# A change to a kernel

A Trainium2 kernel in raw Bass. Each change is traced through the code before it is run; then its result is given, and at the end why.

## The inputs

From the reference program:

~~~python
kernel_name = 'mk_cond_resid_d2_seqx_r8_66e575'
~~~

The reference program's inputs, by name, type and shape:

~~~text
x: float32 [8, 128, 512]
itok_B_0_15: int32 [8]
itok_Bx16_0_63: int32 [8, 16]
itok_B_207_1644: int32 [8]
L0_cond_weight: float32 [16, 512, 512]
L1_cond_Wq: float32 [4096, 512]
L1_cond_Wk: float32 [1024, 512]
L1_cond_Wv: float32 [1024, 512]
L1_cond_Wo: float32 [512, 4096]
L1_cond_q_norm_w: float32 [128]
L1_cond_k_norm_w: float32 [128]
L1_cond_k_cache: float32 [64, 32, 8, 128]
L1_cond_v_cache: float32 [64, 32, 8, 128]
~~~

## The kernel

This version passes the check below. Parts that the changes do not touch are left out, as marked.

~~~python
from contextlib import ExitStack
import numpy as np
import concourse.bass as bass
from concourse import mybir
F32 = mybir.dt.float32
F32R = mybir.dt.float32r
BF16 = mybir.dt.bfloat16
F16 = mybir.dt.float16
I32 = mybir.dt.int32
ALU = mybir.AluOpType
ACT = mybir.ActivationFunctionType
P = 128
NB = 8
NK = 8
G = 4
HID = 512
D = 128
NT = 4
# ... lines 19 to 21 left out
NU = NB * NK
EPS = 1e-6
WC = 512
NWC = 10
NWS = 13
# ... lines 27 to 40 left out
NA = 12
LAST = NU - 1
# ... lines 43 to 57 left out
def at_period(table, period, slot=None):
    found = []
    for hk in range(NK):
# ... lines 61 to 73 left out
def build(nc, x, xt, lw, wall, kv, ids_lens, table, pages, qkw, consts, iota, out):
    with ExitStack() as ctx:
# ... lines 76 to 85 left out
        acc = sb("acc", [P, NB, HID])
        wh = sb("wh", [P, NWS * WC], F32R)
        wl = sb("wl", [P, NWS * WC], F32R)
# ... lines 89 to 92 left out
        iot = sb("iot", [NB, NT * P], F16)
# ... lines 94 to 100 left out
        qh = sb("qh", [P, 2, G * P], F32R)
        ql = sb("ql", [P, 2, G * P], F32R)
        kh = sb("kh", [P, 2, KEYS], F32R)
        kl = sb("kl", [P, 2, KEYS], F32R)
        vh = sb("vh", [P, 2, NT, D], F32R)
        vl = sb("vl", [P, 2, NT, D], F32R)
        vnh = sb("vnh", [P, 3, D], F32R)
        vnl = sb("vnl", [P, 3, D], F32R)
        pr = sb("pr", [P, 2 * G, KEYS])
        turned = sb("turned", [P, 5, G * P], F16)
        pth = sb("pth", [P, 3, G * P], F32R)
        ptl = sb("ptl", [P, 3, G * P], F32R)
        oh = sb("oh", [P, G * P], F32R)
        ol = sb("ol", [P, G * P], F32R)
# ... lines 115 to 125 left out
        tabb = sb("tabb", [P, NB * NT], I32)
# ... lines 127 to 132 left out
        tabf = sb("tabf", [P, NB * NT])
        kidx = sb("kidx", [P, NB * NT], I32)
# ... lines 135 to 137 left out
        qkw_s = acc[:, NB - 4, 0:2 * D]
# ... lines 139 to 141 left out
        sn = acc[:, NB - 2, :].rearrange("p (b f) -> p b f", b=NB)
        cs = acc[:, NB - 3, :].rearrange("p (b f) -> p b f", b=NB)
# ... lines 144 to 149 left out
        rawv = [raw[:, 2 * HID * n + HID:2 * HID * (n + 1)].rearrange("p (t d) -> p t d", t=NT)
# ... lines 151 to 158 left out
        S = pb("S", [P, 2, 512])
        T = pb("T", [P, 2, 512])
        O = pb("O", [P, 512])
        Q = pb("Q", [P, 512])
        KV = pb("KV", [P, 512])
        Y = pb("Y", [P, 512])
# ... lines 165 to 169 left out
        d_out = sem("d_out")
# ... lines 171 to 185 left out
        p_q, p_kv, p_qt, p_kt, p_s, p_t, p_pv, p_y = (
            sem("p_q"), sem("p_kv"), sem("p_qt"), sem("p_kt"), sem("p_s"), sem("p_t"), sem("p_pv"),
            sem("p_y"))
        a_sqk, a_vn, a_sqq, a_exp, a_kc, a_kn, a_q, a_p, a_o = (
            sem("a_sqk"), sem("a_vn"), sem("a_sqq"), sem("a_exp"), sem("a_kc"), sem("a_kn"),
            sem("a_q"), sem("a_p"), sem("a_o"))
        v_max, v_rc, v_qm1, v_qm2, v_km, v_vn, v_kadd = (
            sem("v_max"), sem("v_rc"), sem("v_qm1"), sem("v_qm2"), sem("v_km"), sem("v_vn"),
            sem("v_kadd"))
        v_kn, v_q, v_p, v_o, v_y = sem("v_kn"), sem("v_q"), sem("v_p"), sem("v_o"), sem("v_y")
        g_vhi, g_vlo, g_kc, g_qadd, g_var, g_rst, g_norm = (
            sem("g_vhi"), sem("g_vlo"), sem("g_kc"), sem("g_qadd"), sem("g_var"), sem("g_rst"),
            sem("g_norm"))
        v_sm, a_f1, v_f2, g_pl = sem("v_sm"), sem("a_f1"), sem("v_f2"), sem("g_pl")
        a_norm, v_norm = sem("a_norm"), sem("v_norm")
        copy = nc.dram_tensor("cache_rows", (2 * NK, NB, NPG, PSZ * D), F32, kind="Internal").ap()
        mask_rows = nc.dram_tensor("mask_rows", (NB, NT * P), BF16, kind="Internal").ap()
        kt_regs = [nc.sync.alloc_register(f"page{j}") for j in range(4)]
        id_reg = nc.sync.alloc_register("id")
        copy_regs = [nc.scalar.alloc_register(f"copied{j}") for j in range(8)]
        def bc(src, n):
            return src.unsqueeze(0).broadcast_to([P, n])
        def slot(u, g):
            return (u % 2) * G + g if u < NA else (G * (u - NA) + g) % RING
        def lower16(u, g):
            return pr[:, slot(u, g), 0:KEYS // 2].bitcast(F16)
        def turned_at(u, t):
# ... lines 213 to 222 stand in the diff
            return 16 * ((u - NA) // 2 + 1)
        def load_kt(e, regs, v, t):
            if v >= 2 and t == 0:
                e.wait_ge(g_kc, v - 1)
            first_page = NPG * v + 4 * t
            e.load(regs, page[0:1, first_page:first_page + 4])
            numbers = [e.snap(r, min_val=0, max_val=63) for r in regs]
            for j in range(4):
                k = 4 * t + j
                e.dma_start(
                    rawk[v % 2][:, k * PSZ:(k + 1) * PSZ],
                    kv[1, bass.ds(numbers[j], 1), :].rearrange("a (p n) -> (a p) n", p=P)
                ).then_inc(d_rawk[v % 2], 16)
        def load_k(e, v):
            hk, b = divmod(v, NB)
            if v < NL + NB:
                e.wait_ge(d_copy[b], 16 * NPG)
# ... lines 240 to 245 left out
        def l0_bank(b):
            return Y[:, :] if b <= 3 else KV[:, :]
        def w_cols(hk, c):
            n = (NWC * hk + c) % NWS
            return slice(n * WC, (n + 1) * WC)
# ... lines 251 to 255 left out
        def x_cols(b):
            return slice(b * P, (b + 1) * P)
# ... lines 258 to 261 left out
        def _(e):
            def load_x(b):
# ... lines 264 to 284 left out
                e.dma_start(acc[:, b, :], x[b]).then_inc(d_x[b % 2], 16)
# ... lines 286 to 300 left out
            def load_v(v):
# ... lines 302 to 304 left out
                e.wait_ge(g_vlo, v - 1 if v <= NA else v)
# ... lines 306 to 308 left out
            def turn_upper(u, g):
                if g == 0:
                    if u == NA:
                        e.wait_ge(l_mm, NB)
                    elif u == NA + 1:
                        e.wait_ge(p_t, 5 * NA)
                    else:
                        e.wait_ge(a_p, 5 * (u - 2) + 5)
# ... lines 317 to 319 left out
            def turn_lower(u, g):
                if g == 0:
                    if u == NA:
                        e.wait_ge(l_mm, NB)
                    elif u >= NA + 2:
# ... lines 325 to 328 left out
            def store(w):
                e.wait_ge(v_y, w + 1)
                e.dma_start(out[w % NB], acc[:, w % NB, :]).then_inc(d_out, 16)
# ... lines 332 to 334 left out
            def load_mask(u):
                if u >= 2:
                    e.wait_ge(v_max, 4 * (u - 1))
                e.dma_start(mask[:, u % 2, 0:NT * P], bc(mask_rows[u % NB], NT * P)
# ... lines 339 to 345 left out
            for t in range(2, NT):
                load_kt(e, kt_regs, 0, t)
            e.wait_ge(c_rows, 1)
            e.dma_start(mask_rows, mask[0:NB, 1, 0:NT * P]).then_inc(d_rows, 16)
# ... lines 350 to 353 left out
            for t in range(1, NT):
# ... lines 355 to 357 left out
            for i in range(0, NA):
                if i + 1 >= 2:
                    load_mask(i + 1)
                if i + 2 < NL:
                    for t in range(NT):
                        load_kt(e, kt_regs, i + 2, t)
                else:
                    load_k(e, i + 2)
                if i + 3 < NB:
                    load_x(i + 3)
                if NL <= i + 2 < NA:
                    load_v(i + 2)
                for b, t in copies_of(i):
                    copy_pages(b, t)
                next_weights(i)
            for i in range(NA, NU + 2):
                if NA <= i - 1 < LAST:
                    turn_upper(i - 1, 2)
                    turn_upper(i - 1, 3)
                    turn_lower(i - 1, 2)
# ... lines 378 to 383 stand in the diff
                    copy_pages(b, t)
                if i < LAST:
                    turn_upper(i, 0)
                if i < NU:
                    load_v(i)
                if i < LAST:
                    turn_lower(i, 0)
# ... lines 391 to 400 stand in the diff
                if t == 0:
                    e.wait_ge(c_kidx, 1)
                    if v >= 2:
                        e.wait_ge(g_vlo, v - 1)
                e.indirect_dma_start(
                    out=rawv[v % 2][:, t, :], out_offset=None,
                    in_=kv.rearrange("c a (r d) -> (c a r) d", d=D),
                    in_offset=bass.IndirectOffsetOnAxis(
                        ap=kidx[:, NT * v + t:NT * v + t + 1], axis=0)
                ).then_inc(d_rawv[v % 2], 16)
            def minus(dst, src, hi):
                return e.tensor_tensor(dst, src, hi.bitcast(F32), ALU.subtract)
            def split_w(period, place):
                for hk, c in at_period(LO_POOL, period, place):
                    e.wait_ge(w_hi[c], hk + 1)
                    minus(wl[:, w_cols(hk, c)], w_raw(hk, c), wh[:, w_cols(hk, c)]
# ... lines 417 to 421 left out
            def p_lo(u, t):
# ... lines 423 to 426 left out
                e.wait_ge(p_pv, i - 2)
                if u == NA and t < 3:
                    e.wait_ge(v_p, 5 * NA)
                e.tensor_scalar(ptl[:, i % 3, :], planes[u % 2][1][:, t, :], 1.0 / PS, 1.0,
                                ALU.mult, ALU.mult).then_inc(g_pl, 1)
            def values_hi(u):
# ... lines 433 to 436 left out
                if u >= 2:
                    e.wait_ge(p_pv, 5 * (u - 1))
                e.tensor_scalar(vh[:, u % 2, :, :], rawv[raw_at(u)], 1.0, 1.0, ALU.mult, ALU.mult
                                ).then_inc(g_vhi, 1)
            def values_lo(u):
                e.wait_ge(g_vhi, u + 1)
                minus(vl[:, u % 2, :, :], rawv[raw_at(u)], vh[:, u % 2, :, :]).then_inc(g_vlo, 1)
            def keys_lo(j):
                e.wait_ge(a_kc, j + 1)
                if j >= 2:
                    e.wait_ge(p_s, 4 * (j - 1))
                minus(kl[:, j % 2, 0:512], rawk[raw_at(j)], kh[:, j % 2, 0:512]).then_inc(g_kc, 1)
            def q_sum(j):
                e.wait_ge(v_qm2, j + 1)
                e.tensor_tensor(m1[:, :, :], m1[:, :, :], m2[:, :, :], ALU.add).then_inc(g_qadd, 1)
            def scales(j):
                s = slice(0, G + 1)
                e.wait_ge(a_sqk, j + 1)
                e.wait_ge(a_sqq, j + 1)
                e.tensor_scalar(var[:, j % 2, s], ssq[:, j % 2, s], 1.0, D * EPS, ALU.mult, ALU.add
# ... lines 457 to 460 left out
            def rope_part(n, part):
                src = sn if part < 2 else cs
                wt, scale = ((qw_s, -1.0), (kw_s, ROOT_D))[n]
                half = slice(64 * (part % 2), 64 * (part % 2) + 64)
                dst = tab[:, 2:NB, 2 * n + (part < 2), half]
                wv = wt[:, half].unsqueeze(1).broadcast_to([P, NB - 2, 64])
                e.wait_ge(c_sin if part < 2 else c_cos, 1)
                e.wait_ge(d_small, 16)
                e.tensor_tensor(dst, src[:, 2:NB, :], wv, ALU.mult).then_inc(c_ropew, 1)
                e.wait_ge(c_ropew, {0: 1, 2: 2, 3: 3}[part])
                e.tensor_scalar(dst, dst, -scale if part == 1 else scale, 1.0, ALU.mult,
# ... lines 472 to 477 left out
            e.memset(mask[:, :, NT * P:KEYS], 0.0).then_inc(c_mask_new, 1)
            e.wait_ge(c_mhalf, 1)
            for t in range(NT):
# ... lines 481 to 512 left out
            for i in range(NA + 1, NU + 1):
                j, w = i + 1, i - 1
                nxt = j < NU
# ... lines 516 to 531 left out
        def _(e):
            def rounded(dst, src):
                return e.activation(dst, src, ACT.Copy)
            def split_chunk(hk, c):
                e.wait_ge(d_w[c], 16 * (hk + 1))
                n = NWC * hk + c - NWS
                if n >= 0:
# ... lines 539 to 542 left out
                    elif oc < 6:
                        e.wait_ge(p_kv, u + 1)
                    else:
                        e.wait_ge(p_y, 4 * u + oc - 6 + 1)
                rounded(wh[:, w_cols(hk, c)], w_raw(hk, c)).then_inc(w_hi[c], 1)
            def split_w(period, place):
                for hk, c in at_period(HI_ACT, period, place):
                    split_chunk(hk, c)
            def l0_hi(b):
                e.wait_ge(l_t, b + 1)
                rounded(xh[:, :, x_cols(b)], Q[:, :].rearrange("p (t n) -> p t n", t=4)
                        ).then_inc(l_hi, 1)
            def p_hi(u, t):
                i = 5 * u + t
                if u < NA:
                    e.wait_ge(p_t, i + 1)
                elif u == LAST:
                    e.wait_ge(p_t, 5 * NA + t + 1)
# ... lines 561 to 570 stand in the diff
            def output_hi(o):
# ... lines 572 to 578 stand in the diff
                else:
                    e.wait_ge(d_k[j % 2], 16 * ((j - NL) // 2 + 1))
                if j >= 2:
                    e.wait_ge(p_s, 4 * (j - 1))
                rounded(kh[:, j % 2, 0:512], rawk[raw_at(j)]).then_inc(a_kc, 1)
            def q_squares(j):
                e.wait_ge(v_qm2, j + 1)
                for r in range(G):
                    part = Q[:, r * D:(r + 1) * D]
                    made = e.activation(part, part, ACT.Square, accum_out=ssq[:, j % 2, r:r + 1])
                made.then_inc(a_sqq, 1)
            def k_squares(j):
                e.wait_ge(p_kv, j + 1)
                e.activation(KV[:, 384:512], KV[:, 0:128], ACT.Square,
                             accum_out=ssq[:, j % 2, 4:5]).then_inc(a_sqk, 1)
            def new_v_hi(j):
                if j >= 3:
                    e.wait_ge(p_pv, 5 * (j - 2))
                rounded(vnh[:, j % 3, :], KV[:, 128:256]).then_inc(a_vn, 1)
# ... lines 598 to 610 left out
            def upper_plane(u, g):
                n = u - NA
                e.wait_ge(v_rc, 2 * (NA + n) + g // 2 + 1)
                if n == 0:
                    e.wait_ge(g_kc, NA)
                    e.wait_ge(g_vlo, NA)
# ... lines 617 to 625 left out
            def q_hi(j):
                e.wait_ge(p_qt, j + 1)
                if j >= 2:
                    e.wait_ge(p_s, 4 * (j - 1))
                rounded(qh[:, j % 2, :], T[:, 1, :]).then_inc(a_q, 1)
            def new_k_hi(j):
                e.wait_ge(p_kt, j + 1)
                rounded(kh[:, j % 2, 512:640], KV[:, 256:384]).then_inc(a_kn, 1)
# ... lines 634 to 642 left out
            for g in range(4):
                e.dma_start(tabb[32 * g:32 * g + 32, :],
                            table[g:g + 1, :].broadcast_to([32, NB * NT])).then_inc(d_tab, 16)
# ... lines 646 to 662 left out
            for i in range(-1, NA + 1):
                j, w, o, lb = i + 1, i - 1, i - 2, i + 2
                real, turn = i >= 0, w >= 0
# ... lines 666 to 670 left out
                if real:
# ... lines 672 to 676 left out
                if turn:
                    p_hi(w, 0)
                    p_hi(w, 1)
# ... lines 680 to 682 left out
                if real:
# ... lines 684 to 689 left out
                if turn:
                    p_hi(w, 2)
# ... lines 692 to 694 left out
                if real:
# ... lines 696 to 700 left out
                if turn:
                    p_hi(w, 3)
                    p_hi(w, 4)
                new_k_hi(j)
                if 1 < lb < NB:
                    l0_hi(lb)
                split_w(i, 1)
                if real:
                    exp(i, 3)
                for place in copied[6:8]:
                    copy_page(*place)
            for i in range(NA + 1, NU + 2):
                j, w, o = i + 1, i - 1, i - 2
                real, nxt, turn = i < NU, j < NU, w < NU
                if nxt:
                    keys_hi(j)
                if w < LAST:
                    upper_plane(w, 2)
                    upper_plane(w, 3)
                if real:
# ... lines 721 to 727 stand in the diff
                    new_v_hi(j)
                if real:
                    exp(i, 1)
                split_w(i, 0)
                if nxt:
                    q_hi(j)
                if i + 2 < NU:
                    load_k(e, i + 2)
                if i < LAST:
# ... lines 737 to 750 stand in the diff
                if turn:
                    p_hi(w, 2)
                if nxt:
                    new_k_hi(j)
                if i < LAST:
                    upper_plane(i, 1)
                if turn:
                    p_hi(w, 3)
                if i < LAST:
                    exp(i, 3)
                split_w(i, 1)
                if turn:
                    p_hi(w, 4)
        @block.vector
        def _(e):
            def minus(dst, src, hi):
                return e.tensor_tensor(dst, src, hi.bitcast(F32), ALU.subtract)
            def split_chunk(hk, c):
                e.wait_ge(w_hi[c], hk + 1)
                minus(wl[:, w_cols(hk, c)], w_raw(hk, c), wh[:, w_cols(hk, c)]
# ... lines 771 to 774 left out
            def rope_part(n, part, rest):
                src = sn if part < 2 else cs
                wt, scale = ((qw_s, -1.0), (kw_s, ROOT_D))[n]
                half = slice(64 * (part % 2), 64 * (part % 2) + 64)
                bs = slice(2, NB) if rest else slice(0, 2)
                e.wait_ge(c_sin if part < 2 else c_cos, 1)
                e.wait_ge(d_small, 16)
                e.scalar_tensor_tensor(
                    out=tab[:, bs, 2 * n + (part < 2), half], in0=src[:, bs, :],
                    scalar=-scale if part == 1 else scale,
                    in1=wt[:, half].unsqueeze(1).broadcast_to([P, NB - 2 if rest else 2, 64]),
                    op0=ALU.mult, op1=ALU.mult).then_inc(c_rope, 1)
            def l0_add(b):
                e.wait_ge(l_mm, b + 1)
                e.wait_ge(d_x[b % 2], 16 * (b // 2 + 1))
                e.tensor_tensor(acc[:, b, :], acc[:, b, :], l0_bank(b), ALU.add
                                ).then_inc(l_add, 1)
            def l0_lo(b):
                e.wait_ge(l_hi, b + 1)
                minus(xl[:, :, x_cols(b)], Q[:, :].rearrange("p (t n) -> p t n", t=4),
                      xh[:, :, x_cols(b)]).then_inc(l_lo, 1)
            def key_rows():
# ... lines 797 to 799 left out
                e.tensor_scalar(kidx[:, :], tabf[:, :], 32.0, rowsb[:, 1:2], ALU.mult, ALU.add
                                ).then_inc(c_kidx, 1)
            def largest(u, g):
                if g == 0:
                    if u == 0:
                        e.wait_ge(c_mask_new, 1)
                    e.wait_ge(d_mask[u % 2], 16 * (u // 2 + 1))
                    e.wait_ge(g_rst, u + 1)
                h = G * (u - NA) + g - RING
                if h >= 0:
                    e.wait_ge(d_t2[h // G % 2][h % G], taken(NA + h // G))
                elif u > NA:
                    e.wait_ge(p_t, 5 * NA)
                elif u >= 2 and g == 0:
                    e.wait_ge(p_t, 5 * (u - 1))
                elif u == 1 and g == 0:
                    e.wait_ge(l_mm, 2)
                elif g == 0:
                    e.wait_ge(c_cos, 1)
                e.wait_ge(p_s, 4 * u + g + 1)
                e.tensor_tensor_reduce(
                    pr[:, slot(u, g), :].rearrange("p (a n) -> p a n", a=2), S[:, :, 0:320],
                    mask[:, u % 2, :].rearrange("p (a n) -> p a n", a=2), rst[:, u % 2, g:g + 1], 3e38,
                    ALU.add, ALU.min, nb[:, u % 2, g:g + 1]).then_inc(v_max, 1)
# ... lines 824 to 826 left out
            def scaled_recip(u, half):
                gs = slice(2 * half, 2 * half + 2)
                e.wait_ge(a_exp, 4 * u + gs.stop)
                e.tensor_scalar(sm[:, u % 2, gs], sm[:, u % 2, gs], 1.0 / PS, None,
                                ALU.mult).then_inc(v_sm, 1)
                e.wait_ge(v_sm, 2 * (u - NA) + half + 1)
                e.reciprocal(rc[:, u % 2, gs], sm[:, u % 2, gs]).then_inc(v_rc, 1)
            def norm_last(g):
                e.wait_ge(v_rc, 2 * LAST + 2)
                e.tensor_scalar(pr[:, slot(LAST, g), :], pr[:, slot(LAST, g), :],
                                rc[:, LAST % 2, g:g + 1], None, ALU.mult).then_inc(v_norm, 1)
            def lower_plane(u, g):
                e.wait_ge(a_f1, G * (u - NA) + g + 1)
                e.scalar_tensor_tensor(
                    out=lower16(u, g), in0=pr[:, slot(u, g), :], scalar=rc[:, u % 2, g:g + 1],
                    in1=upper16[:, g, :], op0=ALU.mult, op1=ALU.subtract).then_inc(v_f2, 1)
# ... lines 843 to 854 stand in the diff
                    e.wait_ge(p_qt, j)
                if j in (0, 2):
                    e.wait_ge(c_rope, 4 if j == 0 else ROPE_DVE)
                if j == 2:
                    e.wait_ge(c_ropep, 3)
                e.tensor_tensor(m1[:, :, :], Q[:, :].rearrange("p (r d) -> p r d", r=G),
                                q_part(j, 0), ALU.mult).then_inc(v_qm1, 1)
                if j >= 1:
                    e.wait_ge(g_qadd, j)
                e.tensor_tensor(m2[:, :, :].rearrange("p r (h f) -> p r h f", h=2)[:, :, ::-1, :],
                                Q[:, :].rearrange("p (r h f) -> p r h f", r=G, h=2),
                                q_part(j, 1).rearrange("p r (h f) -> p r h f", h=2), ALU.mult
                                ).then_inc(v_qm2, 1)
            def k_products(j):
                e.wait_ge(a_vn, j + 1)
                if j >= 1:
# ... lines 871 to 873 left out
                e.tensor_tensor(k1[:, :], KV[:, 0:128], tab[:, j % NB, 2, :], ALU.mult)
                e.tensor_tensor(halves(k2[:, :])[:, ::-1, :], halves(KV[:, 0:128]),
                                halves(tab[:, j % NB, 3, :]), ALU.mult).then_inc(v_km, 1)
            def new_v_lo(j):
                e.wait_ge(a_vn, j + 1)
                if j >= 3:
                    e.wait_ge(p_pv, 5 * (j - 2))
                minus(vnl[:, j % 3, :], KV[:, 128:256], vnh[:, j % 3, :]).then_inc(v_vn, 1)
            def k_sum(j):
                e.wait_ge(g_rst, j + 1)
                e.wait_ge(v_km, j + 1)
                e.tensor_tensor_reduce(k1[:, :], k1[:, :], k2[:, :], rst[:, j % 2, 4:5], 3e38,
                                       ALU.add, ALU.min, kmin[:, :]).then_inc(v_kadd, 1)
            def q_lo(j):
                e.wait_ge(a_q, j + 1)
                minus(ql[:, j % 2, :], T[:, 1, :], qh[:, j % 2, :]).then_inc(v_q, 1)
            def new_k_lo(j):
                e.wait_ge(a_kn, j + 1)
                minus(kl[:, j % 2, 512:640], KV[:, 256:384], kh[:, j % 2, 512:640]
                      ).then_inc(v_kn, 1)
            def add_output(o):
# ... lines 895 to 901 stand in the diff
            e.wait_ge(c_lenc, 1)
            e.wait_ge(d_iota, 16)
            e.tensor_scalar(mask[0:NB, 1, 0:NT * P], iot[:, :], lencf[:, 0:1], MASKED, ALU.is_ge,
                            ALU.mult).then_inc(c_rows, 1)
            e.wait_ge(d_ids, 32)
            e.tensor_copy(ilf[:, :], il[:, :]).then_inc(c_ilf, 1)
            e.wait_ge(c_ilf, 1)
            e.tensor_scalar(posf[:, :], lenf, rowsb[:, 0:1], None, ALU.add).then_inc(c_pos, 1)
            e.wait_ge(c_pos, 1)
            for b in range(NB):
                made = e.tensor_scalar(ang[:, b, :], inv_s, posf[:, b:b + 1], None, ALU.mult)
            made.then_inc(c_ang, 1)
            e.wait_ge(c_ang, 1)
            e.tensor_scalar(rnd, ang, float(1.0 / (2 * np.pi)), MAGIC, ALU.mult, ALU.add
                            ).then_inc(c_ang, 1)
            e.wait_ge(c_ang, 2)
            e.tensor_scalar(rnd, rnd, -MAGIC, None, ALU.add).then_inc(c_ang, 1)
            for i, c in enumerate((TWO_PI_1, TWO_PI_2, TWO_PI_3)):
                e.wait_ge(c_ang, 3 + i)
                e.scalar_tensor_tensor(out=ang, in0=rnd, scalar=-c, in1=ang, op0=ALU.mult,
                                       op1=ALU.add).then_inc(c_ang, 1)
# ... lines 923 to 928 left out
            e.tensor_scalar(rnd, rnd, -1.0, HALF_PI, ALU.mult, ALU.add).then_inc(c_ang, 1)
# ... lines 930 to 936 left out
            for part in range(4):
                rope_part(0, part, 0)
            for part in range(4):
                rope_part(1, part, 0)
            for i in range(-1, NA + 1):
                j, w, o, lb = i + 1, i - 1, i - 2, i + 2
                turn = w >= 0
                if o >= 0:
                    output_lo(o)
                if i >= 0:
                    largest(i, 0)
# ... lines 948 to 950 left out
                if turn:
                    p_lo(w, 0)
                if i >= 0:
                    largest(i, 1)
                if turn:
# ... lines 956 to 961 left out
                if i >= 0:
                    largest(i, 2)
                if turn:
# ... lines 965 to 967 left out
                if 0 <= i < NA:
                    recip(i, slice(0, 3))
                if 1 < lb < NB:
                    l0_add(lb)
                if i >= 0:
                    largest(i, 3)
                if i == NA:
                    lower_plane(i, 0)
                if turn:
# ... lines 977 to 985 left out
                if 0 <= i < NA:
                    recip(i, slice(3, 4))
                elif i == NA:
                    lower_plane(i, 1)
                    scaled_recip(i, 1)
                if i == 0:
                    for part in range(4):
                        rope_part(1, part, 1)
                if o >= 0:
                    add_output(o)
            for i in range(NA + 1, NU + 2):
                j, w, o = i + 1, i - 1, i - 2
                real, nxt, turn = i < NU, j < NU, w < NU
                if real:
                    largest(i, 0)
                if w < LAST:
# ... lines 1002 to 1014 stand in the diff
                split_w(i, 0)
                if nxt:
                    new_v_lo(j)
                    k_products(j)
                if i < LAST:
                    scaled_recip(i, 0)
                elif i == LAST:
                    recip(i, slice(0, 2))
                if real:
                    largest(i, 2)
                if nxt:
                    k_sum(j)
                if i < LAST:
                    lower_plane(i, 0)
                if nxt:
                    q_lo(j)
                if real:
                    largest(i, 3)
                if nxt:
                    new_k_lo(j)
                split_w(i, 1)
                if i < LAST:
                    lower_plane(i, 1)
                elif i == LAST:
# ... lines 1039 to 1045 stand in the diff
        def _(e):
            def three(dst, lh, ll, rh, rl, first, last):
                e.matmul(dst, lh, rh, start=first, stop=False)
                e.matmul(dst, lh, rl, start=False, stop=False)
                return e.matmul(dst, ll, rh, start=False, stop=last)
            def four_turned(dst, tiles):
                for i, tile in enumerate(tiles):
                    made = e.transpose(dst[:, i * P:(i + 1) * P], tile, ident[:, :])
                return made
            def l0_part(b, t):
                xs, ws = l0_in(b)
                if t == 0:
                    e.wait_ge(d_xt[b % 2], 16 * (b // 2 + 1))
                    if b >= 4:
                        e.wait_ge(v_vn, b)
                    elif b >= 1:
                        e.wait_ge(l_add, b)
                if b == 0 or t == 0:
                    e.wait_ge(d_lw[b % 2][t], 16 * (b // 2 + 1))
                made = e.matmul(l0_bank(b), xs[:, t, :], ws[:, t, :], start=(t == 0), stop=(t == 3))
                if t == 3:
                    made.then_inc(l_mm, 1)
# ... lines 1068 to 1070 left out
            def l0_turn(b):
                e.wait_ge(l_add, b + 1)
                if b >= 1:
                    e.wait_ge(a_sqq, b)
                four_turned(Q[:, :], [acc[:, b, t * P:(t + 1) * P] for t in range(4)]
                            ).then_inc(l_t, 1)
            def project_q(v):
# ... lines 1078 to 1081 left out
                if v >= 1:
                    e.wait_ge(a_sqq, v)
                for t in range(4):
                    if b == 0:
                        e.wait_ge(w_lo[t], hk + 1)
                    three(Q[:, :], xh[:, t, x_cols(b)], xl[:, t, x_cols(b)], wh[:, w_cols(hk, t)],
                          wl[:, w_cols(hk, t)], t == 0, t == 3).then_inc(p_q, 1)
            def project_kv(v):
# ... lines 1090 to 1093 left out
                if v >= 1:
                    e.wait_ge(v_kn, v)
                for t in range(4):
                    at = w_cols(hk, 4 + t // 2).start + t % 2 * 256
                    ws = slice(at, at + 256)
                    made = three(KV[:, 0:256], xh[:, t, x_cols(b)], xl[:, t, x_cols(b)], wh[:, ws],
                                 wl[:, ws], t == 0, t == 3)
                made.then_inc(p_kv, 1)
            def scores(u, g):
                qs = slice(g * P, (g + 1) * P)
                def part(l, r, first, last):
                    for a in range(2):
                        made = e.matmul(S[:, a, 0:320], l[:, u % 2, qs],
                                        r[:, u % 2, 320 * a:320 * a + 320], start=first, stop=last)
                    return made
                if g == 0:
                    e.wait_ge(a_q, u + 1)
                    e.wait_ge(a_kn, u + 1)
                if u or g:
                    e.wait_ge(v_max, 4 * u + g)
                part(qh, kh, True, False)
                if g == 0:
                    e.wait_ge(g_kc, u + 1)
                    e.wait_ge(v_kn, u + 1)
                part(qh, kl, False, False)
                if g == 0:
                    e.wait_ge(v_q, u + 1)
                part(ql, kh, False, True).then_inc(p_s, 1)
            def turn_p(u, t):
                if t == 0:
                    e.wait_ge(g_norm, 4 * u + 4)
                if t < 2 and u >= 1:
                    e.wait_ge(v_p, 5 * (u - 1) + 4 + t)
                elif t in (2, 3):
                    e.wait_ge(v_p, 5 * u + t if t == 3 else 5 * u + 1)
                elif t == 4:
                    e.wait_ge(v_q, u + 3)
                four_turned(T[:, T_BANK[t], :], [pr[:, slot(u, g), t * P:(t + 1) * P]
                                                 for g in range(G)]).then_inc(p_t, 1)
            def turn_last(t):
                if t == 0:
                    e.wait_ge(a_norm, 2)
                    e.wait_ge(v_norm, 2)
                elif t == 1:
                    e.wait_ge(v_q, NU)
                elif t == 2:
                    e.wait_ge(v_max, 4 * NU)
                elif t == 4:
                    e.wait_ge(v_p, 5 * NA + 1)
                four_turned(turned_at(LAST, t),
                            [pr[:, slot(LAST, g), t * P:(t + 1) * P] for g in range(G)]
                            ).then_inc(p_t, 1)
            def times_v(u, t):
                i = 5 * u + t
# ... lines 1148 to 1181 stand in the diff
                e.wait_ge(g_qadd, v + 1)
                if v > NA + 1:
                    e.wait_ge(v_q, v)
                    if v == NA + 2:
                        e.wait_ge(v_p, 5 * NA)
                elif v >= 2:
                    e.wait_ge(v_p, 5 * (v - 2) + 2)
                four_turned(T[:, 1, :], [m1[:, r, :] for r in range(G)]).then_inc(p_qt, 1)
            def turn_k(v):
                e.wait_ge(v_kadd, v + 1)
                if 3 <= v < NB - 1:
                    e.wait_ge(l_add, v + 2)
                e.transpose(KV[:, 256:384], k1[:, :], ident[:, :]).then_inc(p_kt, 1)
            e.wait_ge(c_ident, 1)
            for _ in range(N_WARM):
                e.transpose(T[:, 1, 0:P], ident[:, :], ident[:, :])
            l0_product(0)
            l0_turn(0)
            for i in range(-1, NA + 1):
                j, w, o, lb = i + 1, i - 1, i - 2, i + 2
                turn, last = w >= 0, o >= 0
                if i >= 0:
                    scores(i, 0)
                if i == 0:
                    l0_turn(1)
                    scores(0, 1)
                project_q(j)
                if turn:
                    turn_p(w, 0)
                    turn_p(w, 1)
                if i > 0:
                    scores(i, 1)
# ... lines 1214 to 1217 left out
                elif lb == 2:
                    l0_product(2)
                if turn:
                    times_v(w, 0)
                if last:
                    project_o(o, 0)
                if i >= 0:
                    scores(i, 2)
                if turn:
# ... lines 1227 to 1231 left out
                if turn:
                    times_v(w, 1)
                if last:
                    project_o(o, 1)
                if 2 < lb < NB:
                    l0_product(lb)
                if i >= 0:
                    scores(i, 3)
                if turn:
                    turn_p(w, 3)
                    turn_p(w, 4)
                turn_k(j)
                if 1 < lb < NB:
                    l0_turn(lb)
                if turn:
                    times_v(w, 2)
                if last:
                    project_o(o, 2)
                if turn:
                    times_v(w, 3)
                if last:
                    project_o(o, 3)
                if turn:
                    times_v(w, 4)
            for i in range(NA + 1, NU):
                j, w, o = i + 1, i - 1, i - 2
                nxt = j < NU
# ... lines 1259 to 1270 stand in the diff
                for r in range(G if nxt else 2):
                    project_o(o, r)
                scores(i, 3)
                if nxt:
                    turn_k(j)
                else:
                    project_o(o, 2)
                    project_o(o, 3)
                for t in range(3):
                    times_v(w, t)
            turn_last(0)
            turn_last(1)
            times_v(LAST - 1, 3)
# ... lines 1284 to 1298 stand in the diff
    import concourse.bacc as bacc
    from concourse.bass_utils import run_bass_kernel_spmd
    c = np.ascontiguousarray
    x = np.asarray(x)
    wq, wk, wv, wo = (np.asarray(w) for w in (L1_cond_Wq, L1_cond_Wk, L1_cond_Wv, L1_cond_Wo))
    def by_head(w, n):
        return w.reshape(NK, n, 4, P).transpose(0, 3, 2, 1)
    wq_h = by_head(wq, 512).reshape(NK, P, 2048)
    wkv_h = np.concatenate([by_head(wk, 128), by_head(wv, 128)], axis=3).reshape(NK, P, 1024)
    wo_h = wo.reshape(HID, NK, G, D).transpose(1, 3, 2, 0).reshape(NK, P, 2048)
    inv = (np.float32(1.0) / np.float32(10000.0) ** (np.arange(0, D, 2, dtype=np.float32) /
                                                    np.float32(D))).astype(np.float32)
    p = np.arange(P)
    consts = np.concatenate([np.stack([p, p % 32, p], axis=1), np.broadcast_to(inv, (P, 64))],
                            axis=1).astype(np.float32)
    iota = np.broadcast_to(np.arange(NT * P, dtype=np.float16), (NB, NT * P))
    arrays = {
# ... lines 1316 to 1319 left out
        "kv": c(np.stack([np.asarray(L1_cond_v_cache).transpose(2, 0, 1, 3).reshape(NK, 64, PSZ * D),
                          np.asarray(L1_cond_k_cache).transpose(2, 0, 3, 1).reshape(NK, 64, PSZ * D)], axis=1
                         ).reshape(2 * NK, 64, PSZ * D)),
        "ids_lens": c(np.concatenate([np.asarray(itok_B_0_15), np.asarray(itok_B_207_1644)])),
        "table": c(np.asarray(itok_Bx16_0_63).reshape(NB * NT, 4).transpose(1, 0)),
# ... lines 1325 to 1342 left out
~~~

## The check

Each version is built for the chip and then run in the instruction-level simulator with its race detector on. The run must end, and the outputs must be finite and agree with the reference within bounds. A version can fail by a data race, a semaphore race, a deadlock, NaN or inf, wrong values, a read of memory that it has not written, or a refusal by the build. The simulator fills memory that was never written with NaN and refuses most reads of bytes that still belong to an earlier tile.

## Change 1, to the kernel above

~~~diff
--- before.py
+++ after.py
@@ -213,10 +213,14 @@
             if u == LAST:
                 return S[:, t - 2, :] if t in (2, 3) else T[:, t % 2, :]
             return T[:, T_BANK[t], :]
-        def o_bank(u):
-            return Q[:, :] if u == LAST else O[:, :]
-        def y_bank(u):
-            return KV[:, :] if u == LAST else Y[:, :]
+        def p_place(parts, u, t):
+            if u == LAST and t >= 3:
+                return (qh, ql)[parts][:, t - 3, :]
+            return (pth, ptl)[parts][:, (5 * u + t) % 3, :]
+        def last_o(half):
+            return Q[:, 0:256] if half == 0 else S[:, 0, 256:512]
+        def last_y(half):
+            return KV[:, 0:256] if half == 0 else O[:, 256:512]
         def raw_at(u):
             return u % 2 if u < NA else 0
         def taken(u):
@@ -378,6 +382,8 @@
                     turn_lower(i - 1, 3)
                 if i + 1 < NU:
                     load_mask(i + 1)
+                if i - 3 >= NU - NB:
+                    store(i - 3)
                 if i == NA:
                     load_k(e, i + 2)
                 for b, t in copies_of(i):
@@ -391,10 +397,11 @@
                     turn_upper(i, 1)
                     turn_lower(i, 1)
                 next_weights(i)
-                if i - 3 >= NU - NB:
-                    store(i - 3)
-            store(NU - 1)
-            e.wait_ge(d_out, 16 * NB)
+            for half in range(2):
+                e.wait_ge(v_y, NU + half)
+                e.dma_start(out[NB - 1, :, 256 * half:256 * half + 256],
+                            acc[:, NB - 1, 256 * half:256 * half + 256]).then_inc(d_out, 16)
+            e.wait_ge(d_out, 16 * (NB + 1))
         @block.gpsimd
         def _(e):
             def gather_v(v, t):
@@ -561,10 +568,12 @@
                 elif t == 0:
                     for g in range(G):
                         e.wait_ge(d_t1[u % 2][g], taken(u))
-                if i >= 3:
+                if u == LAST and t >= 3:
+                    e.wait_ge(p_s, 4 * (u + t - 3))
+                elif i >= 3:
                     e.wait_ge(p_pv, i - 2)
                 if u < NA or u == LAST:
-                    rounded(pth[:, i % 3, :], turned_at(u, t)).then_inc(a_p, 1)
+                    rounded(p_place(0, u, t), turned_at(u, t)).then_inc(a_p, 1)
                 else:
                     e.activation(pth[:, i % 3, :], planes[u % 2][0][:, t, :], ACT.Copy,
                                  scale=1.0 / PS).then_inc(a_p, 1)
@@ -572,7 +581,13 @@
                 e.wait_ge(p_pv, 5 * o + 5)
                 if o >= 1:
                     e.wait_ge(p_y, 4 * o)
-                rounded(oh[:, :], o_bank(o)).then_inc(a_o, 1)
+                rounded(oh[:, :], O[:, :]).then_inc(a_o, 1)
+            def last_output_hi(half):
+                e.wait_ge(p_pv, 5 * LAST + 1 + half)
+                if half == 0:
+                    e.wait_ge(p_y, 4 * LAST)
+                part = slice(256 * half, 256 * half + 256)
+                rounded(oh[:, part], last_o(half)).then_inc(a_o, 1)
             def keys_hi(j):
                 if j < NL:
                     e.wait_ge(d_rawk[j % 2], 256 * (j // 2 + 1))
@@ -721,7 +736,10 @@
                     exp(i, 0)
                 if nxt:
                     q_squares(j)
-                if w != LAST:
+                if o == LAST:
+                    last_output_hi(0)
+                    last_output_hi(1)
+                elif w != LAST:
                     output_hi(o)
                 if nxt:
                     k_squares(j)
@@ -737,14 +755,16 @@
                     upper_plane(i, 0)
                 elif i == LAST:
                     norm_last(0)
+                    p_hi(w, 0)
                     exp(i, 2)
                     norm_last(1)
+                    p_hi(w, 1)
                     exp(i, 3)
-                if turn:
+                if turn and i != LAST:
                     p_hi(w, 0)
                 if w == LAST:
                     output_hi(w - 1)
-                if turn:
+                if turn and i != LAST:
                     p_hi(w, 1)
                 if i < LAST:
                     exp(i, 2)
@@ -843,12 +863,21 @@
             def p_lo(u, t):
                 i = 5 * u + t
                 e.wait_ge(a_p, i + 1)
-                minus(ptl[:, i % 3, :], turned_at(u, t), pth[:, i % 3, :]).then_inc(v_p, 1)
+                minus(p_place(1, u, t), turned_at(u, t), p_place(0, u, t)).then_inc(v_p, 1)
             def q_part(v, which):
                 return tab[:, v % NB, which, :].unsqueeze(1).broadcast_to([P, G, D])
             def output_lo(o):
                 e.wait_ge(a_o, o + 1)
-                minus(ol[:, :], o_bank(o), oh[:, :]).then_inc(v_o, 1)
+                minus(ol[:, :], O[:, :], oh[:, :]).then_inc(v_o, 1)
+            def last_output_lo(half):
+                e.wait_ge(a_o, NU + half)
+                part = slice(256 * half, 256 * half + 256)
+                minus(ol[:, part], last_o(half), oh[:, part]).then_inc(v_o, 1)
+            def last_add(half):
+                e.wait_ge(p_y, 4 * LAST + 1 + half)
+                part = slice(256 * half, 256 * half + 256)
+                e.tensor_tensor(acc[:, NB - 1, part], acc[:, NB - 1, part], last_y(half), ALU.add
+                                ).then_inc(v_y, 1)
             def q_products(j):
                 e.wait_ge(p_q, 4 * j + 4)
                 if j >= 1:
@@ -895,7 +924,7 @@
                 e.wait_ge(p_y, 4 * o + 4)
                 if o < NB:
                     e.wait_ge(l_t, o + 1)
-                e.tensor_tensor(acc[:, o % NB, :], acc[:, o % NB, :], y_bank(o), ALU.add
+                e.tensor_tensor(acc[:, o % NB, :], acc[:, o % NB, :], Y[:, :], ALU.add
                                 ).then_inc(v_y, 1)
             e.wait_ge(d_lenc, 16)
             e.tensor_copy(lencf[:, :], lenc[:, :]).then_inc(c_lenc, 1)
@@ -1002,13 +1031,16 @@
                     lower_plane(w, 2)
                 if nxt:
                     q_products(j)
+                if i == LAST:
+                    largest(i, 1)
                 if w < LAST:
                     lower_plane(w, 3)
-                if real:
+                if i < LAST:
                     largest(i, 1)
                 if w == LAST:
                     p_lo(w, 0)
-                output_lo(o)
+                if o < LAST:
+                    output_lo(o)
                 if w == LAST:
                     for t in range(1, 5):
                         p_lo(w, t)
@@ -1039,7 +1071,14 @@
                     recip(i, slice(2, 4))
                     norm_last(2)
                     norm_last(3)
-                add_output(o)
+                if w == LAST:
+                    last_output_lo(0)
+                    last_output_lo(1)
+                if o < LAST:
+                    add_output(o)
+                else:
+                    last_add(0)
+                    last_add(1)
                 if i < LAST:
                     scaled_recip(i, 1)
         @block.tensor
@@ -1148,34 +1187,52 @@
                 if t == 0:
                     e.wait_ge(g_vlo, u + 1)
                     e.wait_ge(v_vn, u + 1)
-                    if u == LAST:
-                        e.wait_ge(a_sqq, NU)
-                    elif u >= 1:
+                    if u >= 1:
                         e.wait_ge(v_o, u)
                 if u < NA:
                     e.wait_ge(v_p, i + 1)
-                elif u == LAST:
-                    e.wait_ge(v_p, 5 * NA + t + 1)
                 else:
                     e.wait_ge(a_p, i + 1)
                     e.wait_ge(g_pl, i + 1 - 5 * NA)
                 hi = vh[:, u % 2, t, :] if t < NT else vnh[:, u % 3, :]
                 lo = vl[:, u % 2, t, :] if t < NT else vnl[:, u % 3, :]
-                three(o_bank(u), hi, lo, pth[:, i % 3, :], ptl[:, i % 3, :], t == 0, t == 4
+                three(O[:, :], hi, lo, pth[:, i % 3, :], ptl[:, i % 3, :], t == 0, t == 4
                       ).then_inc(p_pv, 1)
+            def last_times_v(t, half):
+                u, part = LAST, slice(256 * half, 256 * half + 256)
+                if t == 0 and half == 0:
+                    e.wait_ge(g_vlo, NU)
+                    e.wait_ge(v_vn, NU)
+                    e.wait_ge(a_sqq, NU)
+                if half == 0:
+                    e.wait_ge(v_p, 5 * NA + t + 1)
+                hi = vh[:, u % 2, t, :] if t < NT else vnh[:, u % 3, :]
+                lo = vl[:, u % 2, t, :] if t < NT else vnl[:, u % 3, :]
+                made = three(last_o(half), hi, lo, p_place(0, u, t)[:, part],
+                             p_place(1, u, t)[:, part], t == 0, t == 4)
+                if t == 4:
+                    made.then_inc(p_pv, 1)
+            def last_project(r, half):
+                if r == 0 and half == 0:
+                    e.wait_ge(v_kn, NU)
+                if r in (0, 2) and half == 0:
+                    e.wait_ge(v_o, NU + r // 2)
+                hi, lo = w_cols(NK - 1, 6 + r).start + 256 * half, w_cols(NK - 1, 6 + r).start + 256 * half
+                made = three(last_y(half), oh[:, r * P:(r + 1) * P], ol[:, r * P:(r + 1) * P],
+                             wh[:, hi:hi + 256], wl[:, lo:lo + 256], r == 0, r == 3)
+                if r == 3:
+                    made.then_inc(p_y, 1)
             def project_o(u, r):
                 hk = u // NB
                 if r == 0:
                     e.wait_ge(v_o, u + 1)
-                    if u == LAST:
-                        e.wait_ge(v_kn, NU)
-                    elif u >= 1:
+                    if u >= 1:
                         e.wait_ge(v_y, u)
                     elif NB > 3:
                         e.wait_ge(l_add, 4)
                 if u % NB == 0:
                     e.wait_ge(w_lo[6 + r], hk + 1)
-                three(y_bank(u), oh[:, r * P:(r + 1) * P], ol[:, r * P:(r + 1) * P],
+                three(Y[:, :], oh[:, r * P:(r + 1) * P], ol[:, r * P:(r + 1) * P],
                       wh[:, w_cols(hk, 6 + r)], wl[:, w_cols(hk, 6 + r)], r == 0, r == 3
                       ).then_inc(p_y, 1)
             def turn_q(v):
@@ -1259,12 +1316,14 @@
                 scores(i, 0)
                 if nxt:
                     project_q(j)
-                scores(i, 1)
+                    scores(i, 1)
                 if o >= NA:
                     times_v(o, 3)
                     times_v(o, 4)
                 if nxt:
                     project_kv(j)
+                else:
+                    scores(i, 1)
                 scores(i, 2)
                 if nxt:
                     turn_q(j)
@@ -1284,15 +1343,21 @@
             times_v(LAST - 1, 4)
             turn_last(2)
             turn_last(3)
-            times_v(LAST, 0)
+            last_times_v(0, 0)
             project_o(LAST - 1, 0)
-            times_v(LAST, 1)
+            last_times_v(1, 0)
             turn_last(4)
             for r in range(1, G):
                 project_o(LAST - 1, r)
-                times_v(LAST, r + 1)
-            for r in range(G):
-                project_o(LAST, r)
+                last_times_v(r + 1, 0)
+            for t in range(5):
+                last_times_v(t, 1)
+            for r in range(2):
+                for half in range(2):
+                    last_project(r, half)
+            for half in range(2):
+                for r in range(2, G):
+                    last_project(r, half)
 def kernel(x, itok_B_0_15, itok_Bx16_0_63, itok_B_207_1644, L0_cond_weight, L1_cond_Wq, L1_cond_Wk,
            L1_cond_Wv, L1_cond_Wo, L1_cond_q_norm_w, L1_cond_k_norm_w, L1_cond_k_cache,
            L1_cond_v_cache):
~~~

### Trace

1. The hunks, with NU = 64, LAST = 63, NA = 12.
- `o_bank`/`y_bank` go. `p_place` puts tiles t = 3, 4 of unit 63 in `qh`/`ql` slots 0, 1. `last_o` is Q[0:256] or S[0][256:512], `last_y` is KV[0:256] or O[256:512].
- Sync: `store(i - 3)` moves earlier. The last store is two halves on `v_y` 64, 65, and `d_out` ends at 144.
- `p_hi` waits on `p_s` for t ≥ 3 of unit 63. `last_output_hi` is new, and `p_hi(62, 0)`, `p_hi(62, 1)` move earlier.
- Vector: `p_lo` uses `p_place`. `last_output_lo` and `last_add` are new, and `largest(63, 1)` moves.
- Tensor: `last_times_v` and `last_project` are new, `scores(63, 1)` moves, and the tail is rewritten.

2. Semaphore counts.
- `p_pv` is 315 after `times_v(62, 4)`, then 316 and 317 at t == 4 of each half. `last_output_hi` waits for 316 and 317.
- `a_o` and `v_o` reach 63 at o = 62, then 64 and 65, which matches `NU + half` and `NU + r // 2`.
- `p_y` is 252 after `project_o(62, 3)`, then 253 and 254, as `last_add` expects.
- `v_y` is 63 after `add_output(62)`, then 64 and 65.
- Stores: i = 59 to 65 give 7, plus 2 halves; 9 × 16 = 144 = `16 * (NB + 1)`.

3. Is `qh`/`ql` free when P tiles land there? `p_hi(63, 3)` waits `p_s` ≥ 252, the end of `scores(62, 3)`, the last reader of slot 0. `p_hi(63, 4)` waits 256, the end of unit 63, which reads slot 1. `p_lo` follows through `a_p`. `last_times_v(t, 0)` waits `v_p` ≥ 61 + t before reading. Both tensors are F32R with G·P = 512 columns, like `pth`.

4. `pth` slots for unit 63: i = 315, 316, 317 give slots 0, 1, 2. The waits `p_pv` ≥ 313, 314, 315 cover `times_v(62, 2..4)`. No later write reuses these slots, so the half-1 rereads see intact data.

5. Can `last_times_v(0, 1)` overwrite S[0][256:512] while S[0] is still read? `turned_at(63, 2)` is S[:, 0, :], read by `p_hi(63, 2)` and `p_lo(63, 2)`. `last_times_v(2, 0)` waits `v_p` ≥ 63, the completion of `p_lo(63, 2)`, and half 1 is issued after it. The Trainium skill, "PSUM — Partial Sum Buffer", states that matmuls start and complete in program order, so that wait closes it. S[0] and S[1] are 2 KiB each, separate banks, and each group is alone in its bank.

6. `last_y(0)` in KV. `v_kn` ≥ 64 covers `new_k_lo(63)` and, through `a_kn`, `new_k_hi(63)`; this is the wait removed from `project_o` and placed in `last_project`. `last_y(1)` in O: `output_lo(62)` is the last reader. `project_o(62, 0)` waits `v_o` ≥ 63 and precedes `last_project` on the tensor queue. The groups in KV and O interleave but sit in different banks, so each `start` clears only its own bits.

7. `oh`/`ol`. `last_output_hi(0)` waits `p_y` ≥ 252, so `project_o(62, 3)` has finished reading both. Half 1 has no such wait of its own. It is issued behind half 0 on the same queue, and its `p_pv` ≥ 317 comes from a matmul after `project_o(62, 3)`. `last_output_lo` follows through `a_o`. `last_project` r = 0, 1 read columns 0:256 after `v_o` ≥ 64. r = 2, half 0 waits 65 and comes before every other read of 256:512. Scalar and vector reads of Q and of S[0] are serial through `a_o`. Q is 512 wide (heads × tokens), so the halves are heads 0-1 and 2-3, consistent with `oh`.

8. Deadlock at scalar i = 64? The order is `p_hi(63, 0)`, `output_hi(62)`, `p_hi(63, 1..4)`. The tensor tail is `turn_last` 0, 1, `times_v(62, 3..4)`, `turn_last` 2, 3, `last_times_v(0, 0)` (`v_p` 61), `project_o(62, 0)` (`v_o` 63, `v_y` 62), `last_times_v(1, 0)`, `turn_last(4)`.
- `p_hi(63, 0)` needs `p_t` 61 and `p_pv` 313, both from earlier tensor work.
- `output_hi(62)` needs `p_pv` 315 and `p_y` 248, both issued before the blocking points.
- Vector i = 64 runs `p_lo(63, 0)`, `output_lo(62)`, `p_lo(63, 1..4)`, then `last_output_lo` 0 and 1, then `add_output(62)`. The tensor queue needs no `v_y` ≥ 63, and `a_o` 64, 65 need only `p_pv` 316, 317 and `p_y` 252. No cycle forms.
- Vector i = 65 has o = 63 and runs only `last_add` 0 and 1.

9. Does the early `p_hi(62, 0)` at scalar i = 63 block `exp(63, 2)`? It waits `d_t1` for unit 62 and `p_pv` ≥ 308. `p_hi(62, 1)` waits 309. These are `times_v(61, 2)` and `times_v(61, 3)`. At tensor i = 63 the order is `scores(63, 0)`, `times_v(61, 3)`, `times_v(61, 4)`, `scores(63, 1)`, so both come early. `times_v(61, 3..4)` need `a_p` 309, 310 from scalar i = 62. The last `d_t1` increment comes from `turn_upper(62, 3)` on sync i = 63, which presumably follows `upper_plane(62, 3)` at the head of scalar i = 63. The bodies of `turn_upper` and scalar `norm_last` are left out.

10. `largest(63, 1)` now precedes `lower_plane(62, 3)`. With h = 205 − RING it waits on a `d_t2` of an earlier head. A cycle needs that head to be (62, 3) or later, h ≥ 203, so RING ≤ 2. `pr` has 8 slots, and with such a ring `largest(63, 0)` would already wait on a plane it precedes in the passing order. It also waits `p_s` ≥ 254, from `scores(63, 1)`. That call needs `v_max` 253 and the preceding `times_v(61, 3..4)`, which need `g_pl` for unit 61 and not `lower_plane(62, 3)`. `v_max` increments keep their order.

11. The moved `store`. At sync i = 63, `store(60)` waits `v_y` ≥ 61, from the end of vector i = 62, and now sits ahead of `load_v(63)`.
- `add_output(60)` needs `project_o(60, ·)` in tensor i = 62, which follows `times_v(60, 4)`.
- Earlier in vector i = 62, `largest(62, ·)` needs `d_mask` and `d_t2` from sync i ≤ 62, or from the turns at the head of i = 63, which precede the store.
- Those head turns are of unit 62, heads 2 and 3. They depend on scalar i = 63 `upper_plane`, which needs `scaled_recip(62, 1)` and not `load_v(63)`.
- In general `store(i − 3)` needs vector i − 1 only, which depends on nothing later in sync i.

12. Output halves. Each DMA reads `acc[:, 7, half]` after `v_y` 64 or 65. `last_add(1)` writes disjoint columns from the half-0 DMA. `acc[:, 7]` was last written by `add_output(55)`, many waits earlier on the vector queue. The `w_lo` wait of `project_o`, which `last_project` does not have, applied only for u % NB == 0. Weight columns `start + 256 * half` match the output halves. Each matmul writes 256 fp32 columns inside one bank, and each vector operation has one PSUM input.

13. Weighing. The counts agree, each new write has a wait or a tensor-order chain, and no cycle appears in the printed lines. The riskiest new access is the matmul into S[0][256:512], closed by `e.wait_ge(v_p, 5 * NA + t + 1)` at t = 2. The remaining doubt lies in the unprinted bodies around the reordered `p_hi(62, ·)`. The forecast is a pass.

Verdict before the run: it passes the check (chance of passing: 80 in 100).

### Result

The version passed the check. It also gave the right result on a Trainium2 chip.

## Why change 1 passed

A near version failed with a data race:

~~~text
PsumBankConflict: PSUM bank conflict (core 0): Activation READ(Q) and the earlier PE WRITE(Q) both use PSUM bank 5, partitions 0-31, and nothing orders them: the earlier instruction is PE instruction #5481 and engine Activation is only synchronized with PE instructions through #5466.
Prior Instruction I-20526 :  PE Matmult out=[dt.float32@Q_set+256:[[512, 128], [1, 256]]] in=[dt.float32r@qh_set+768:[[1024, 128], [1, 256]], dt.float32r@vnl_set:[[384, 128], [1, 128]]] start_tensor_calc=False stop_tensor_calc=True tile_size=(128, 128) tile_position=(0, 0)  update:S[p_pv]++1
[cut]
~~~

From that version to this one:

~~~diff
--- before.py
+++ after.py
@@ -214,10 +214,10 @@
                 return S[:, t - 2, :] if t in (2, 3) else T[:, t % 2, :]
             return T[:, T_BANK[t], :]
-        def o_bank(u):
-            return Q[:, :] if u == LAST else O[:, :]
         def p_place(parts, u, t):
             if u == LAST and t >= 3:
                 return (qh, ql)[parts][:, t - 3, :]
             return (pth, ptl)[parts][:, (5 * u + t) % 3, :]
+        def last_o(half):
+            return Q[:, 0:256] if half == 0 else S[:, 0, 256:512]
         def last_y(half):
             return KV[:, 0:256] if half == 0 else O[:, 256:512]
@@ -582,5 +582,5 @@
                 if o >= 1:
                     e.wait_ge(p_y, 4 * o)
-                rounded(oh[:, :], o_bank(o)).then_inc(a_o, 1)
+                rounded(oh[:, :], O[:, :]).then_inc(a_o, 1)
             def last_output_hi(half):
                 e.wait_ge(p_pv, 5 * LAST + 1 + half)
@@ -588,5 +588,5 @@
                     e.wait_ge(p_y, 4 * LAST)
                 part = slice(256 * half, 256 * half + 256)
-                rounded(oh[:, part], o_bank(LAST)[:, part]).then_inc(a_o, 1)
+                rounded(oh[:, part], last_o(half)).then_inc(a_o, 1)
             def keys_hi(j):
                 if j < NL:
@@ -869,9 +869,9 @@
             def output_lo(o):
                 e.wait_ge(a_o, o + 1)
-                minus(ol[:, :], o_bank(o), oh[:, :]).then_inc(v_o, 1)
+                minus(ol[:, :], O[:, :], oh[:, :]).then_inc(v_o, 1)
             def last_output_lo(half):
                 e.wait_ge(a_o, NU + half)
                 part = slice(256 * half, 256 * half + 256)
-                minus(ol[:, part], o_bank(LAST)[:, part], oh[:, part]).then_inc(v_o, 1)
+                minus(ol[:, part], last_o(half), oh[:, part]).then_inc(v_o, 1)
             def last_add(half):
                 e.wait_ge(p_y, 4 * LAST + 1 + half)
@@ -1209,5 +1209,5 @@
                 hi = vh[:, u % 2, t, :] if t < NT else vnh[:, u % 3, :]
                 lo = vl[:, u % 2, t, :] if t < NT else vnl[:, u % 3, :]
-                made = three(o_bank(u)[:, part], hi, lo, p_place(0, u, t)[:, part],
+                made = three(last_o(half), hi, lo, p_place(0, u, t)[:, part],
                              p_place(1, u, t)[:, part], t == 0, t == 4)
                 if t == 4:
~~~

The weak place is the early read of half 0. `last_output_hi(0)` waits `p_pv` ≥ 316 and `p_y` ≥ 252, so it can run while `last_times_v(t, 1)` still writes half 1. The line that keeps this right is `return Q[:, 0:256] if half == 0 else S[:, 0, 256:512]`, which gives each half its own bank.

The rule comes from the Trainium skill, "PSUM — Partial Sum Buffer": two engines on one bank and quadrant collide even at disjoint columns. The message applies the same rule.

The near version wrote and read both halves through `o_bank(LAST)[:, part]`, all in Q. I-20526 is the last matmul of `last_times_v(4, 1)`: output `Q_set+256`, `qh_set+768` (slot 1 at 512, plus 256), `vnl`, and the `p_pv` increment. The Activation read is cut from the message, but the waits identify it as `last_output_hi(0)`, since `last_output_hi(1)` waits for 317, the increment of I-20526 itself. It is synchronized through #5466, and #5481 lies 15 later, which equals 5 tiles × 3 matmuls of half 1. `last_output_lo(0)` has the same exposure there (not run to that point).

In the original kernel the read of Q waited `p_pv` ≥ `5 * o + 5`, after every write. In this version S[0] is free for half 1 because `last_times_v(2, 0)` waits `v_p` ≥ 63. The near version on a chip is not run.

The trace in hindsight. Step 5 decided it with "each group is alone in its bank", together with the counts 316 and 317 of step 2. No step asked whether the read of half 0 overlaps the matmuls of half 1, the conflict that the near version shows. Step 13 ranked the overwrite of S[0] as riskiest instead.

Step 9 guessed ("presumably") at the left-out body of `turn_upper`. Step 10 rested on the unprinted `RING`, and step 11 on the left-out turn waits. The pass and the chip run settle those doubts: the moved `p_hi(62, ·)`, `largest(63, 1)` and `store` did not deadlock.

To carry over. When a PSUM result is split into column halves so that the first half is evacuated early, check that the half being read and the half still being written by matmuls lie in different banks, or that the read waits for the last write to that bank.
